# Preparation work moved from the GpSimd queue to ScalarE, with edge splitting and the first TensorE batch reordered

A Trainium2 kernel in raw Bass, reviewed for correctness before it was run.

## The reference

~~~python
import numpy as np
import jax
import jax.numpy as jnp
def _softmax(x, axis=-1):
    return jax.nn.softmax(x, axis=axis)
def _gelu(x):
    return jax.nn.gelu(x, approximate=True)
def _silu(x):
    return jax.nn.silu(x)
def _sigmoid(x):
    return jax.nn.sigmoid(x)
def _layernorm(x, axis=-1, eps=1e-05):
    m = jnp.mean(x, axis=axis, keepdims=True)
    v = jnp.var(x, axis=axis, keepdims=True)
    return (x - m) / jnp.sqrt(v + eps)
def _scatter_add(tgt, idx, src, axis=0):
    return tgt.at[idx].add(src)
def _segment_sum(src, seg, n):
    return jax.ops.segment_sum(src, seg, n)
kernel_name = 'mk_gnn_preln_d1_gnn_r8_056af2'
def setup_inputs(seed: int=0):
    np.random.seed(seed)
    _w = jnp.asarray
    def _rec_inputs():
        import jax
        import jax.numpy as jnp
        _gk = jax.random.key(seed)
        x = -0.000202 + 1 * jax.random.normal(jax.random.fold_in(_gk, 1), (6250, 128), jnp.float32)
        _s = jax.random.randint(jax.random.fold_in(_gk, 2), (50000,), 0, 6250, jnp.int32)
        _d = jax.random.randint(jax.random.fold_in(_gk, 3), (50000,), 0, 6250, jnp.int32)
        _loop = jnp.arange(6250, dtype=jnp.int32)
        src = jnp.concatenate([_s, _d, _loop])
        dst = jnp.concatenate([_d, _s, _loop])
        _o = jnp.argsort(dst, stable=True)
        src = src[_o]
        dst = dst[_o]
        edge_attr_128 = -8.16379e-05 + 0.999858 * jax.random.normal(jax.random.fold_in(_gk, 12), (106250, 128), jnp.float32)
        return (x, src, dst, edge_attr_128)
    x, src, dst, edge_attr_128 = _rec_inputs()
    def _L0_gnn_setup():
        import jax, jax.numpy as jnp
        import numpy as np
        N_NODES = 6250
        N_EDGES = 100000
        NODE_DIM = 128
        EDGE_DIM = 128
        OUT_FEATS = 128
        key = jax.random.key(seed)
        k1, k2, k3, k4, k5, k6 = jax.random.split(key, 6)
        node_features = jax.random.normal(k1, (N_NODES, NODE_DIM), dtype=jnp.float32)
        edge_features = jax.random.normal(k2, (N_EDGES, EDGE_DIM), dtype=jnp.float32)
        src = jax.random.randint(k3, (N_EDGES,), 0, N_NODES, dtype=jnp.int32)
        dst = jax.random.randint(k4, (N_EDGES,), 0, N_NODES, dtype=jnp.int32)
        in_dim = 2 * NODE_DIM + EDGE_DIM
        W = jax.random.normal(k5, (OUT_FEATS, in_dim), dtype=jnp.float32) / np.sqrt(in_dim)
        b = jax.random.normal(k6, (OUT_FEATS,), dtype=jnp.float32) * 0.01
        return {'node_features': node_features, 'edge_features': edge_features, 'src': src, 'dst': dst, 'W': W, 'b': b}
    _L0_gnn_all = _L0_gnn_setup()
    _L0_gnn_in = {k: v for k, v in _L0_gnn_all.items() if k in ('W', 'b')}
    del _L0_gnn_all
    return {'x': x, 'src': src, 'dst': dst, 'edge_attr_128': edge_attr_128, 'L0_gnn_W': _L0_gnn_in['W'], 'L0_gnn_b': _L0_gnn_in['b']}
def reference(x, src, dst, edge_attr_128, L0_gnn_W, L0_gnn_b):
    import jax
    import jax.numpy as jnp
    def _L0_gnn_ref(node_features, edge_features, src, dst, W, b):
        import jax, jax.numpy as jnp
        import numpy as np
        N_NODES = 6250
        N_EDGES = 100000
        NODE_DIM = 128
        EDGE_DIM = 128
        OUT_FEATS = 128
        agg_src = jax.ops.segment_sum(node_features[src], dst, num_segments=N_NODES)
        agg_edge = jax.ops.segment_sum(edge_features, dst, num_segments=N_NODES)
        h = jnp.concatenate([node_features, agg_src, agg_edge], axis=1)
        h = h @ W.T + b
        return jax.nn.relu(h)
    h = jnp.maximum(_layernorm(x, axis=-1), 0.0)
    x = x + _L0_gnn_ref(h, edge_attr_128, src, dst, L0_gnn_W, L0_gnn_b)
    return x
_drawn_inputs = setup_inputs
def setup_inputs(seed=0):
    import zlib
    import numpy as np
    out = dict(_drawn_inputs(seed))
    spreads = {}
    factors = {'L0_gnn_b': 27.172}
    for name, (base, spread) in spreads.items():
        noise = np.random.default_rng([zlib.crc32(name.encode()), seed]).standard_normal(out[name].shape)
        drawn = base * np.exp(spread * noise) if base else spread * noise
        out[name] = jnp.asarray(drawn.astype(out[name].dtype))
    for name, factor in factors.items():
        out[name] = (out[name] * factor).astype(out[name].dtype)
    return out
~~~

## The kernel before

This version passed the check below.

Parts that the change does not touch are left out, as marked.

~~~python
import numpy as np
import concourse.bass as bass
import concourse.mybir as mybir
from concourse.alu_op_type import AluOpType as ALU
from contextlib import ExitStack
F32 = mybir.dt.float32
F16 = mybir.dt.float16
BF16 = mybir.dt.bfloat16
I32 = mybir.dt.int32
ACT = mybir.ActivationFunctionType
AX = mybir.AxisListType.X
P = 128
EPS = 1e-5
LO_SCALE = 2.0 ** 11
def build(nc, x, src, dst, edge_attr, w, b, out):
    nodes, feats = x.shape
    edges = src.shape[0]
    assert feats == P
    K = 5
    BATCH = K * P
    FULL = edges // BATCH
    TAIL = edges - FULL * BATCH
    assert 2 <= TAIL <= P and FULL % 2 == 0
    HALF = FULL // 2
    NB = FULL + 1
    ROWS2 = NB - P
    WIN = 48
    NG_ = 4
    NSEL = 4
    TILES = -(-nodes // P)
    LAST = nodes - (TILES - 1) * P
    CT = 7
    CHUNKS = TILES // CT
    assert TILES == CHUNKS * CT
    HALVES = [(0, 4), (4, CT)]
    HT = 4 * P
    COUNTED = HALF * BATCH
    GN = 10
    CW = TILES * GN
    BODY = 8
    PRE = HALF % BODY
    BODIES = HALF // BODY
    GPS = 4
    SB_STEPS = 4
    SB_GROUPS = GPS * SB_STEPS
    SBN = SB_GROUPS * GN
    GROUPS = BODIES * BODY * GPS
    SBS = GROUPS // SB_GROUPS
    SHIFT = 32
    UROWS = COUNTED // SHIFT
    UC = -(-UROWS // P)
    ULAST = UROWS - (UC - 1) * P
    GH = GROUPS // 2
    BIG = 1.0e6
    assert BODY == 2 * SB_STEPS and CW <= 512 and 2 * SBN <= 512 and PRE == 3
    WIDE = 448
    NWIDE = -(-nodes // WIDE)
    AGG = max(NWIDE * WIDE, nodes + WIN, TILES * P)
    assert AGG % 2 == 0 and CHUNKS == 7
    ctx = ExitStack()
    with ctx:
        def sb(name, shape, dt=F32):
            return ctx.enter_context(nc.sbuf_tensor(name, shape, dt))
        def pb(name):
            return ctx.enter_context(nc.psum_tensor(name, [P, 512], F32))
        def sem(name):
            return ctx.enter_context(nc.semaphore(name))
        h_dram = nc.dram_tensor("h_dram", [nodes, 2 * feats], F16, kind="Internal").ap()
        hx = sb("hx", [P, TILES, P])
        xh = sb("xh", [P, TILES * P])
        h16 = xh[:, :].bitcast(F16).rearrange("p (t a f) -> p t a f", a=2, t=TILES)
        x_again = xh[:, :].rearrange("p (t f) -> p t f", t=TILES)
        agg = sb("agg", [P, 2, AGG])
        w_sb = sb("w_sb", [P, 3, P])
        wT = sb("wT", [P, 3, P])
# ... lines 76 to 130 left out
        COUNTS = TILES * SBN
# ... lines 132 to 232 left out
        ADDS = adds_before(BODIES) + 2 + 1 + 4
        block = ctx.enter_context(nc.Block())
        @block.sync
        def _(sp):
            for o, (a, v) in enumerate(((2, dst), (0, src))):
                sp.dma_start(rows_i[:, a, :], v[0:P * BATCH].rearrange("(n e) -> n e", e=BATCH)).then_inc(s_rows[o], 16)
                sp.dma_start(rows_i[0:ROWS2 - 1, a + 1, :],
                             v[P * BATCH:FULL * BATCH].rearrange("(n e) -> n e", e=BATCH)).then_inc(s_rows[o], 16)
                sp.dma_start(rows_i[ROWS2 - 1:ROWS2, a + 1, 0:TAIL],
                             v[FULL * BATCH:edges].rearrange("(n e) -> n e", n=1)).then_inc(s_rows[o], 16)
                sp.dma_start(rows_i[ROWS2 - 1:ROWS2, a + 1, TAIL:BATCH],
                             v[(FULL - 1) * BATCH + TAIL:FULL * BATCH].rearrange("(n e) -> n e", n=1)).then_inc(s_rows[o], 16)
                if o == 0:
                    for c in range(2, CHUNKS):
                        sp.dma_start(hx[:, c * CT:c * CT + full_tiles(c), :],
                                     node_tiles(x, c * CT, c * CT + full_tiles(c))).then_inc(s_x[c], 16)
                    sp.wait_ge(s_xpad, 1)
                    sp.dma_start(hx[0:LAST, TILES - 1, :], x[(TILES - 1) * P:nodes, :]).then_inc(s_x[CHUNKS - 1], 16)
            sp.dma_start(w_sb[:, :, :].rearrange("o c f -> o (c f)"), w).then_inc(s_w, 16)
            sp.dma_start(b_row[0:1, :], b.rearrange("(o f) -> o f", o=1)).then_inc(s_w, 16)
            sp.wait_ge(s_ffill, 1)
            for a, v in ((1, dst), (0, src)):
                sp.dma_start(uv_i[:, a, 0:UC - 1, :],
                             bass.AP(v.tensor, v.offset, [[SHIFT, P], [SHIFT * P, UC - 1], [1, P]])).then_inc(s_uv, 16)
                sp.dma_start(uv_i[0:ULAST, a, UC - 1, :],
                             bass.AP(v.tensor, v.offset + SHIFT * P * (UC - 1), [[SHIFT, ULAST], [1, P]])).then_inc(s_uv, 16)
            for a, v in ((0, src), (1, dst)):
                sp.dma_start(tail_i[0:TAIL, a:a + 1], v[FULL * BATCH:edges].rearrange("(e o) -> e o", o=1)).then_inc(s_tail_i, 16)
# ... lines 261 to 265 left out
            for c in range(CHUNKS):
                sp.wait_ge(s_lo, c + 1)
                t0, t1 = c * CT, c * CT + full_tiles(c)
                sp.dma_start(node_tiles(h_dram, t0, t1),
                             h16[:, t0:t1, :, :].rearrange("p t a f -> p t (a f)")).then_inc(s_hstored, 16)
            sp.dma_start(h_dram[(TILES - 1) * P:nodes, :],
                         h16[0:LAST, TILES - 1, :, :].rearrange("p a f -> p (a f)")).then_inc(s_hstored, 16)
            for i in range(2, PRE):
                sp.wait_ge(s_eused, i - 1)
# ... lines 275 to 291 left out
            for c in range(CHUNKS):
                for a in range(2):
                    sp.wait_ge(s_fo[a], c + 1)
                t0, t1 = c * CT, c * CT + full_tiles(c)
                sp.dma_start(node_tiles(out, t0, t1), hx[:, t0:t1, :]).then_inc(s_out, 16)
            sp.dma_start(out[(TILES - 1) * P:nodes, :], hx[0:LAST, TILES - 1, :]).then_inc(s_out, 16)
            sp.wait_ge(s_out, 16 * (CHUNKS + 1))
        @block.gpsimd
        def _(pool):
            pool.memset(ident[:, :], 0.0).then_inc(s_zero, 1)
            pool.memset(ones[:, :], 1.0).then_inc(s_const, 1)
            pool.wait_ge(s_zero, 1)
            pool.affine_select(out=ident[:, :], in_=ident[:, :], compare_op=ALU.not_equal, fill=1.0, base=0,
                               pattern=[[-1, P]], channel_multiplier=1).then_inc(s_const, 1)
            pool.iota(iota_i[:, :], pattern=[[1, 512]], base=0, channel_multiplier=0).then_inc(s_iota, 1)
            pool.iota(part_i[:, :], pattern=[[0, 1]], base=0, channel_multiplier=1).then_inc(s_iota, 1)
            pool.memset(ones16[:, :], 1.0).then_inc(s_const, 1)
            pool.memset(ones_bf[:, :], 1.0).then_inc(s_const, 1)
            def zero_sums(q):
                pool.memset(agg[:, q // 2, q % 2 * (AGG // 2):(q % 2 + 1) * (AGG // 2)], 0.0).then_inc(s_const, 1)
            for o, a in enumerate((2, 0)):
                if o:
                    zero_sums(0)
                pool.wait_ge(s_rows[o], 16 * 4)
                for z in range(2):
                    n = (P, ROWS2)[z]
                    pool.tensor_copy(out=rows[0:n, a + z, :], in_=rows_i[0:n, a + z, :]).then_inc(s_rowsf, 1)
            for c in range(CHUNKS):
                pool.wait_ge(s_h, c + 1)
                pool.tensor_copy(out=h16[:, c * CT:(c + 1) * CT, 0, :], in_=hx[:, c * CT:(c + 1) * CT, :]).then_inc(s_hi, 1)
                if c < 3:
                    zero_sums(c + 1)
                else:
                    if c == 3:
                        pool.wait_ge(s_tr, 2)
                    pool.wait_ge(s_half_i, c - 2)
                    pool.tensor_copy(out=parts[:, c - 3, :, :], in_=half_i).then_inc(s_parts, 1)
            def gather(rows_, dest, index, done):
                pool.indirect_dma_start(out=dest, out_offset=None, in_=h_dram,
                                        in_offset=bass.IndirectOffsetOnAxis(ap=index, axis=0)).then_inc(done, 16)
            def gather_batch(slot, done):
                for k in range(K):
                    gather(P, gathered[:, slot, k, :, :].rearrange("p a f -> p (a f)"), idx_now[:, slot, k:k + 1], done)
            pool.wait_ge(s_hstored, 16 * (CHUNKS + 1))
            for i in range(PRE):
                pool.wait_ge(s_idx, i + 1)
                gather_batch(i % NG_, s_gath[i % NG_])
            with pool.Fori(0, BODIES) as m:
                for st in range(BODY):
                    pool.wait_ge(s_idx, step_of(m, st) + 1)
                    pool.sem_inc(s_go, 1)
                    gather_batch((PRE + st) % NG_, s_gath[(PRE + st) % NG_])
            pool.wait_ge(s_tail_i, 32)
            pool.wait_ge(s_step, HALF - NG_ + 1)
            gather(TAIL, gathered[0:TAIL, HALF % NG_, 0, :, :].rearrange("p a f -> p (a f)"), tail_i[0:TAIL, 0:1], s_gtail)
            pool.wait_ge(s_flag, 1)
            flag = pool.value_load(flag_i[0:1, 0:1], min_val=0, max_val=1)
            with pool.If(flag != 0):
                with pool.Fori(0, FULL) as n:
                    pool.wait_ge(s_gidx, n + 1)
                    pool.sem_inc(s_go, 1)
                    gather_batch(0, s_gg)
                pool.wait_ge(s_ga, FULL * NWIDE + 1)
                gather(TAIL, gathered[0:TAIL, 0, 0, :, :].rearrange("p a f -> p (a f)"), tail_i[0:TAIL, 0:1], s_gg)
        @block.scalar
        def _(act):
            for c in range(2):
                act.dma_start(hx[:, c * CT:(c + 1) * CT, :], node_tiles(x, c * CT, (c + 1) * CT)).then_inc(s_x[c], 16)
            def deviation(c):
                t = slice(c * CT, (c + 1) * CT)
                act.wait_ge(s_var, c + 1)
                nc.scalar.activation(std[:, t], mv[:, t, 1], ACT.Sqrt, bias=eps[:, :]).then_inc(s_std, 1)
            def h_of(c):
                act.wait_ge(s_norm, c + 1)
                for t in range(c * CT, (c + 1) * CT):
                    last = nc.scalar.activation(hx[:, t, :], hx[:, t, :], ACT.Relu, bias=shift[:, t:t + 1],
                                                scale=rstd[:, t:t + 1])
                last.then_inc(s_h, 1)
            def low_part(c):
                act.wait_ge(s_rest, c + 1)
                nc.scalar.activation(h16[:, c * CT:(c + 1) * CT, 1, :],
                                     h_rest[:, c % 2, :].rearrange("p (t f) -> p t f", t=CT),
                                     ACT.Copy, scale=LO_SCALE).then_inc(s_lo, 1)
            def copy_hT(c):
                for a, (t0, t1) in enumerate(HALVES):
                    n = (t1 - t0) * P
                    act.wait_ge(s_hT, 2 * c + a + 1)
                    nc.scalar.copy(hT[:, a, 0:n], half[a][:, 0:n]).then_inc(s_hTc, 1)
            def copy_node_part(c):
                act.wait_ge(s_rest, c + 1)
                for a, (t0, t1) in enumerate(HALVES):
                    n = (t1 - t0) * P
                    act.wait_ge(s_u, 2 * c + a + 1)
                    nc.scalar.copy(hx[:, c * CT + t0:c * CT + t1, :].rearrange("p t f -> p (t f)"),
                                   half[a][:, 0:n]).then_inc(s_uc, 1)
            deviation(0)
            for c in range(CHUNKS + 2):
                if c + 1 < CHUNKS:
                    deviation(c + 1)
                if c < CHUNKS:
                    h_of(c)
                if c >= 2:
                    copy_node_part(c - 2)
                if 1 <= c <= CHUNKS:
                    low_part(c - 1)
                if c == 1:
                    act.wait_ge(s_wTp, 1)
                    nc.scalar.copy(wT[:, :, :].rearrange("f c o -> f (c o)"), half[1][:, 0:3 * P]).then_inc(s_wT, 1)
                if 1 <= c <= CHUNKS:
                    copy_hT(c - 1)
                if c == 2:
                    act.wait_ge(s_tr, 2)
                    for bank, (k0, k1) in zip(spread, ((0, 3), (3, K))):
                        nc.scalar.copy(idx[:, k0:k1, :], bank[0][:, 0:(k1 - k0) * NB].rearrange("p (k n) -> p k n", n=NB)
                                       ).then_inc(s_idxc, 1)
            def stage(i, slot):
                nc.scalar.copy(idx_now[:, slot, :],
                               idx[:, :, bass.ds(i + HALF, 1)].rearrange("p k o -> p (k o)")).then_inc(s_idx, 1)
            def half_onehots(i, slot):
                act.wait_ge(s_hot, i + 1)
                nc.scalar.copy(onehot16[:, slot, 0, :, :], onehot[:, slot, 1, :, :])
                nc.scalar.activation(onehot16[:, slot, 1, :, :], onehot[:, slot, 1, :, :], ACT.Copy,
                                     scale=1.0 / LO_SCALE).then_inc(s_hot16, 1)
            act.wait_ge(s_idxc, 2)
            for i in range(PRE + 1):
                stage(i, i % NG_)
            for i in range(PRE):
                half_onehots(i, i % 2)
            def act_step(m, st):
                i, slot = step_of(m, st), st // SB_STEPS
                first_body = isinstance(m, int) and m == 0
                act.wait_ge(s_step, i + 2 - NG_)
                stage(i + 1, (PRE + st + 1) % NG_)
                if st % SB_STEPS == 0 and not first_body:
                    act.wait_ge(s_sums, 2 * m + slot - 1)
                for r in range(GPS):
                    n = GPS * (st % SB_STEPS) + r
                    act.wait_ge(s_cnt, m * (BODY * GPS) + (GPS * st + r + 1))
                    nc.scalar.copy(counts[slot][:, :, n * GN:(n + 1) * GN],
                                   cnt[r % 2][:, 0:CW].rearrange("p (a d) -> p a d", d=GN)).then_inc(s_cntc, 1)
# ... lines 432 to 434 left out
            with act.Fori(1, BODIES) as m:
                for st in range(BODY):
                    act_step(m, st)
            act.wait_ge(s_sums, SBS)
            for c in range(CHUNKS):
                t0, t1 = c * CT, c * CT + full_tiles(c)
                act.dma_start(x_again[:, t0:t1, :], node_tiles(x, t0, t1)).then_inc(s_xagain[c], 16)
            act.dma_start(x_again[0:LAST, TILES - 1, :], x[(TILES - 1) * P:nodes, :]).then_inc(s_xagain[CHUNKS - 1], 16)
            act.wait_ge(s_flag, 1)
            flag = act.value_load(flag_i[0:1, 0:1], min_val=0, max_val=1)
            with act.If(flag != 0):
                with act.Fori(0, FULL) as n:
                    act.wait_ge(s_ga, n * NWIDE + 1)
                    nc.scalar.copy(idx_now[:, 0, :], idx[:, :, bass.ds(n, 1)].rearrange("p k o -> p (k o)")).then_inc(s_gidx, 1)
        @block.vector
        def _(dve):
            steps = [0]
            def then(ins):
                steps[0] += 1
                ins.then_inc(s_dve, 1)
                dve.wait_ge(s_dve, steps[0])
            nc.vector.memset(hx[:, TILES - 1, :], 0.0).then_inc(s_xpad, 1)
            nc.vector.memset(uv_i[:, :, UC - 1, :], 0).then_inc(s_ffill, 1)
            then(nc.vector.memset(eps[:, :], EPS))
            def split_bias():
# ... lines 460 to 471 left out
            def find_windows():
                dve.wait_ge(s_rowsf, 2)
                nr = (P, ROWS2)
                for a in range(2):
                    nc.vector.tensor_reduce(lo[0:nr[a], a:a + 1], rows[0:nr[a], 2 + a, :], AX, ALU.min)
                    last = nc.vector.tensor_reduce(hi[0:nr[a], a:a + 1], rows[0:nr[a], 2 + a, :], AX, ALU.max)
                then(last)
                dve.wait_ge(s_const, 3)
                for a in range(2):
                    nc.vector.tensor_scalar(diag[0:nr[a], a, 0:nr[a]], ident[0:nr[a], 0:nr[a]], lo[0:nr[a], a:a + 1], None,
# ... lines 482 to 488 left out
            def use_windows():
                dve.wait_ge(s_base, 1)
                nc.vector.tensor_copy(base[:, :], half[0][:, 0:NB])
                nc.vector.tensor_copy(base_i[0:1, :], half[0][0:1, 0:NB])
                then(nc.vector.tensor_copy(flag_w[0:1, 0:1], half[0][0:1, NB:NB + 1]))
                dve.wait_ge(s_tr, 1)
                for bank, (k0, k1) in zip(spread, ((0, 3), (3, K))):
                    nc.vector.tensor_tensor(rel[:, k0:k1, :], bank[1][:, 0:(k1 - k0) * NB].rearrange("p (k n) -> p k n", n=NB),
                                            base[:, :].unsqueeze(1).broadcast_to([P, k1 - k0, NB]),
                                            ALU.subtract).then_inc(s_trc, 1)
                dve.wait_ge(s_trc, 2)
                dve.wait_ge(s_tail_i, 32)
                nc.vector.tensor_tensor(tail_rel[0:TAIL, :], tail_i[0:TAIL, 1:2], base[0:TAIL, FULL:NB], ALU.subtract)
                for i in range(2):
                    make_onehot(i, i)
            def find_starts():
                dve.wait_ge(s_uv, 64)
                nc.vector.tensor_copy(row0[:, :], uv_i[:, 1, :, 0])
                nc.vector.tensor_scalar(first[:, :], iota[:, 0:GROUPS], float(GN), None, ALU.mult)
                then(nc.vector.tensor_scalar(part32[:, :], part[:, :], float(SHIFT), None, ALU.mult))
                then(nc.vector.tensor_scalar(beyond[:, :], iota[:, 0:P], part32[:, 0:1],
                                             float(COUNTED - SHIFT * P * (UC - 1)), ALU.add, ALU.is_ge))
                then(nc.vector.scalar_tensor_tensor(out=row0[:, UC - 1:UC], in0=beyond[:, 0:1], scalar=BIG,
                                                    in1=row0[:, UC - 1:UC], op0=ALU.mult, op1=ALU.add))
                for c in range(UC):
                    if c >= 2:
                        dve.wait_ge(s_gtu, c - 1)
                    nc.vector.tensor_scalar(first_gt[:, c % 2, :], first[:, :], row0[:, c:c + 1], None,
                                            ALU.is_gt).then_inc(s_gt, 1)
            def split_edges(n):
                v, o = divmod(n, 2)
                if n == 0:
                    dve.wait_ge(s_uv, 64)
                else:
                    dve.wait_ge(s_parts, n)
                shift_, op = ((7, ALU.arith_shift_right), (P - 1, ALU.bitwise_and))[o]
                nc.vector.tensor_scalar(half_i, uv_i[:, v, :, :], shift_, None, op).then_inc(s_half_i, 1)
            dve.wait_ge(s_iota, 2)
            nc.vector.tensor_copy(iota[:, :], iota_i[:, :])
            nc.vector.tensor_copy(iota16[:, :], iota_i[:, :])
            then(nc.vector.tensor_copy(part[:, :], part_i[:, :]))
            for c in range(CHUNKS + 2):
                if c < CHUNKS:
                    dve.wait_ge(s_x[c], 16 if c < CHUNKS - 1 else 32)
                    for t in range(CT):
                        last = nc.vector.bn_stats(stats[:, t, :], hx[:, c * CT + t, :])
                    then(last)
                    for t in range(CT):
                        last = nc.vector.bn_aggr(mv[:, c * CT + t, :], stats[:, t, :])
                    last.then_inc(s_var, 1)
                    dve.wait_ge(s_var, c + 1)
                if 1 <= c <= CHUNKS:
                    t = slice((c - 1) * CT, c * CT)
                    dve.wait_ge(s_std, c)
                    then(nc.vector.reciprocal(rstd[:, t], std[:, t]))
                    nc.vector.scalar_tensor_tensor(out=shift[:, t], in0=mv[:, t, 0], scalar=-1.0, in1=rstd[:, t],
                                                   op0=ALU.mult, op1=ALU.mult).then_inc(s_norm, 1)
                if c >= 2:
                    n = c - 2
                    dve.wait_ge(s_hi, n + 1)
                    if n >= 2:
                        dve.wait_ge(s_lo, n - 1)
                    nc.vector.scalar_tensor_tensor(
                        out=h_rest[:, n % 2, :].rearrange("p (t f) -> p t f", t=CT),
                        in0=h16[:, n * CT:(n + 1) * CT, 0, :], scalar=-1.0, in1=hx[:, n * CT:(n + 1) * CT, :],
                        op0=ALU.mult, op1=ALU.add).then_inc(s_rest, 1)
                if c == 1:
                    find_windows()
                if c == 2:
                    split_bias()
                    use_windows()
                if 3 <= c < 7:
                    split_edges(c - 3)
                if c == 6:
                    find_starts()
            dve.wait_ge(s_start, 1)
            t_start = t_a[:, :, :].rearrange("p j g -> p (j g)")
            then(nc.vector.tensor_scalar(t_start, sums[0][:, 0:GROUPS], -1.0, 0.0, ALU.add, ALU.max))
            for j in range(2):
                last = nc.vector.tensor_scalar(start[:, j, :], t_start, part[:, 0:1], float(j * P // SHIFT),
                                               ALU.subtract, ALU.add)
            then(last)
            dve.wait_ge(s_parts, 4)
            then(nc.vector.scalar_tensor_tensor(out=parts[:, 2, UC - 1, :], in0=beyond[:, :], scalar=float(P),
                                                in1=parts[:, 2, UC - 1, :], op0=ALU.mult, op1=ALU.add))
            for hh in range(2):
                g = slice(hh * GH, (hh + 1) * GH)
                for c in range(UC):
                    n = hh * UC + c
                    if n >= NSEL:
                        dve.wait_ge(s_selu, n + 1 - NSEL)
                    nc.vector.tensor_scalar(select[:, n % NSEL, :, :], start[:, :, g], float(c * P), None,
                                            ALU.is_equal).then_inc(s_sel, 1)
                dve.wait_ge(s_selu, (hh + 1) * UC)
                tile_, lane_, dhi, dlo = (z[:, 0:2 * GH].rearrange("p (j g) -> p j g", j=2) for z in chosen)
                nc.vector.tensor_copy(lane[:, :, g], lane_)
                nc.vector.tensor_copy(t_b[:, :, :], dlo)
                then(nc.vector.tensor_copy(key[:, :, g], tile_))
                nc.vector.scalar_tensor_tensor(out=t_a[:, :, :], in0=dhi, scalar=float(P), in1=t_b[:, :, :],
                                               op0=ALU.mult, op1=ALU.add).then_inc(s_keyread, 1)
                dve.wait_ge(s_keyread, hh + 1)
                then(nc.vector.tensor_tensor(t_a[:, :, :], t_a[:, :, :],
                                             first[:, g].unsqueeze(1).broadcast_to([P, 2, GH]), ALU.subtract))
# ... lines 592 to 597 left out
                then(nc.vector.scalar_tensor_tensor(out=t_a[:, :, :], in0=t_a[:, :, :], scalar=1.0,
                                                    in1=t_b[:, :, :], op0=ALU.add, op1=ALU.mult))
                nc.vector.tensor_scalar(key[:, :, g], t_a[:, :, :], -1.0, None, ALU.add).then_inc(s_keys, 1)
            dve.wait_ge(s_keys, 2)
            dve.wait_ge(s_total, 1)
            then(nc.vector.tensor_copy(flag_c[0:1, 0:1], half[0][0:1, 0:1]))
            then(nc.vector.tensor_scalar(flag_c[0:1, 0:1], half[0][0:1, 1:2], flag_c[0:1, 0:1], float(COUNTED),
                                         ALU.add, ALU.not_equal))
            then(nc.vector.tensor_tensor(flag_c[0:1, 0:1], flag_c[0:1, 0:1], flag_w[0:1, 0:1], ALU.add))
            nc.vector.tensor_scalar(flag_i[0:1, 0:1], flag_c[0:1, 0:1], 1.0, None, ALU.min).then_inc(s_flag, 1)
            def add_window(n, slot, col, before):
                at = dve.value_load(base_i[0:1, bass.ds(n, 1)], min_val=0, max_val=nodes - 1)
                dve.wait_ge(s_add, before)
                a = 2 if col else 1
                nc.vector.tensor_tensor(agg[:, 0:a, bass.ds(at, WIN)], agg[:, 0:a, bass.ds(at, WIN)],
                                        acc[slot][:, col:col + a * WIN].rearrange("p (a w) -> p a w", a=a),
                                        ALU.add).then_inc(s_add, 1)
            def add_step(i, slot, before):
                dve.wait_ge(s_step, i + 1)
                add_window(i, slot, 0, before)
                add_window(i + HALF, slot, WIN, before + 1)
            def add_superblock(n, slot, before):
                dve.wait_ge(s_sums, n + 1)
                dve.wait_ge(s_add, before)
                at = agg[:, 1, bass.ds(n * SBN, SBN)]
                nc.vector.scalar_tensor_tensor(out=at, in0=sums[slot][:, SBN:2 * SBN], scalar=1.0 / LO_SCALE, in1=at,
                                               op0=ALU.mult, op1=ALU.add).then_inc(s_add, 1)
                dve.wait_ge(s_add, before + 1)
                nc.vector.tensor_tensor(at, at, sums[slot][:, 0:SBN], ALU.add).then_inc(s_add, 1)
            dve.wait_ge(s_const, 8)
            add_step(0, 0, 0)
            make_onehot(2, 0)
            add_step(1, 1, 2)
            def dve_step(m, st):
                i = step_of(m, st)
                first_body = isinstance(m, int) and m == 0
                before = adds_after(m, st - 1)
                if st % SB_STEPS == 0 and not first_body:
                    slot = st // SB_STEPS
                    add_superblock(2 * m + (slot - 2), slot, before)
                    before = before + 2
                for r in range(GPS):
                    g = m * (BODY * GPS) + (GPS * st + r)
                    if not (first_body and st == 0):
                        dve.wait_ge(s_cnt, g + (1 - GPS))
                    for j in range(2):
# ... lines 644 to 663 left out
            nc.vector.tensor_scalar(onehot16[0:TAIL, slot, 1, 0, :], onehot[0:TAIL, slot, 0, 0, :], 1.0 / LO_SCALE,
                                    None, ALU.mult).then_inc(s_hot, 1)
            add_step(HALF - 1, (HALF - 1) % 2, done)
            add_superblock(SBS - 2, SBS % 2, done + 2)
# ... lines 668 to 673 left out
            with dve.If(flag != 0):
                nc.vector.memset(agg[:, :, :], 0.0).then_inc(s_ga, 1)
                def wide_sums(ks, windows, targets):
                    with dve.Fori(0, NWIDE) as j:
# ... lines 678 to 690 left out
                with dve.Fori(0, FULL) as n:
                    dve.wait_ge(s_ga, n * NWIDE + 1)
                    nc.vector.tensor_scalar(left[:, :], rel[:, :, bass.ds(n, 1)].rearrange("p k o -> p (k o)"),
                                            base[:, bass.ds(n, 1)], None, ALU.add).then_inc(s_gl, 1)
                    dve.wait_ge(s_gg, (16 * K) * n + 16 * K)
                    nc.vector.scalar_tensor_tensor(out=whole, in0=gathered[:, 0, :, 1, :], scalar=1.0 / LO_SCALE,
# ... lines 697 to 705 left out
            for c in range(CHUNKS):
                dve.wait_ge(s_xagain[c], 16 if c < CHUNKS - 1 else 32)
                for a, (t0, t1) in enumerate(HALVES):
                    n = (t1 - t0) * P
                    o = hx[:, CT * c + t0:CT * c + t1, :].rearrange("p t f -> p (t f)")
                    xs = x_again[:, CT * c + t0:CT * c + t1, :].rearrange("p t f -> p (t f)")
                    dve.wait_ge(s_fp, 2 * c + a + 1)
                    nc.vector.tensor_tensor(o, o, half[a][:, 0:n], ALU.add).then_inc(s_ft, 1)
                    dve.wait_ge(s_ft, 2 * c + a + 1)
                    nc.vector.scalar_tensor_tensor(out=o, in0=o, scalar=0.0, in1=xs, op0=ALU.max,
                                                   op1=ALU.add).then_inc(s_fo[a], 1)
        @block.tensor
        def _(pe):
            nr = (P, ROWS2)
            pe.wait_ge(s_const, 3)
            for o, v in enumerate((1, 0)):
                pe.wait_ge(s_rowsf, 2 * o + 2)
                for bank, (k0, k1) in zip(spread, ((0, 3), (3, K))):
                    for k in range(k0, k1):
                        for a in range(2):
                            c0 = (k - k0) * NB + a * P
                            last = nc.tensor.transpose(
                                bank[v][:, c0:c0 + nr[a]],
                                rows[0:nr[a], 2 * v + a, :].rearrange("n (p k) -> n k p", k=K)[:, k, :],
                                ident[0:nr[a], 0:nr[a]])
                last.then_inc(s_tr, 1)
                if o == 0:
                    pe.wait_ge(s_diag, 1)
# ... lines 734 to 737 left out
                    nc.tensor.matmul(half[0][:, NB:NB + 1], ones[0:ROWS2, :], wide_span[0:ROWS2, 1:2], start=False,
                                     stop=True).then_inc(s_base, 1)
            pe.wait_ge(s_w, 32)
            for c in range(3):
# ... lines 742 to 745 left out
            pe.wait_ge(s_bparts, 1)
            pe.wait_ge(s_const, 5)
            for c in range(CHUNKS):
                pe.wait_ge(s_h, c + 1)
                for a, (t0, t1) in enumerate(HALVES):
                    if c:
                        pe.wait_ge(s_uc, 2 * c + a - 1)
                    for t in range(t0, t1):
                        last = nc.tensor.transpose(half[a][:, (t - t0) * P:(t - t0 + 1) * P], hx[:, c * CT + t, :],
# ... lines 755 to 767 left out
                if c == 4:
                    pe.wait_ge(s_idxc, 2)
                    pe.wait_ge(s_trc, 2)
                    for c in range(UC):
                        pe.wait_ge(s_gt, c + 1)
                        last = nc.tensor.matmul(sums[0][:, 0:GROUPS], ones16[:, :], first_gt[:, c % 2, :], start=(c == 0),
                                                stop=(c == UC - 1))
                        last.then_inc(s_gtu if c < UC - 1 else s_start, 1)
            def products(out_, rows_, left_, right):
                for k in range(len(left_)):
                    last = nc.tensor.matmul(out_, left_[k][0:rows_], right[k][0:rows_], start=(k == 0),
                                            stop=(k == len(left_) - 1))
                return last
            def by_k(v):
                return [v[:, k, :] for k in range(K)]
            for hh in range(2):
                if hh:
                    pe.wait_ge(s_keyread, 1)
                for c in range(UC):
                    pe.wait_ge(s_sel, hh * UC + c + 1)
                    for v in range(4):
                        last = nc.tensor.matmul(chosen[v][:, 0:2 * GH], parts[:, v, c, :],
                                                select[:, (hh * UC + c) % NSEL, :, :].rearrange("p j g -> p (j g)"),
                                                start=(c == 0), stop=(c == UC - 1))
                    last.then_inc(s_selu, 1)
            pe.wait_ge(s_keys, 2)
            pe.wait_ge(s_uc, 2 * CHUNKS)
            nc.tensor.matmul(half[0][:, 0:2], ones[:, :], seen[:, :], start=True, stop=True).then_inc(s_total, 1)
            def sum_step(i, slot, gslot, fill, gfill):
                pe.wait_ge(s_edge[slot], 16 * fill + 16)
                pe.wait_ge(s_hot, i + 1)
                for g in range(2):
                    last = products(acc[slot][:, g * WIN:(g + 1) * WIN], P, by_k(edge_rows[:, slot, g, :, :]),
                                    by_k(onehot[:, slot, g, :, :]))
                last.then_inc(s_eused, 1)
                pe.wait_ge(s_gath[gslot], (16 * K) * gfill + 16 * K)
                pe.wait_ge(s_hot16, i + 1)
                products(acc[slot][:, 2 * WIN:3 * WIN], P,
                         [gathered[:, gslot, k, a, :] for k in range(K) for a in range(2)],
                         [onehot16[:, slot, a, k, :] for k in range(K) for a in range(2)]).then_inc(s_step, 1)
            for i in range(PRE):
                if i == 2:
                    pe.wait_ge(s_add, 2)
                sum_step(i, i % 2, i % NG_, i // 2, i // NG_)
            pe.wait_ge(s_lo, CHUNKS)
            def sum_superblock(slot, part, a0, a1):
                for a in range(a0, a1):
                    last = nc.tensor.matmul(sums[slot][:, part * SBN:(part + 1) * SBN], h16[:, a, part, :],
                                            counts[slot][:, a, :], start=(a == 0), stop=(a == TILES - 1))
                return last
            QUARTERS = [(0, 0, (TILES + 1) // 2), (0, (TILES + 1) // 2, TILES),
                        (1, 0, (TILES + 1) // 2), (1, (TILES + 1) // 2, TILES)]
            def pe_step(m, st):
                i = step_of(m, st)
                first_body = isinstance(m, int) and m == 0
                def count(groups):
                    for r in groups:
# ... lines 825 to 834 left out
                if later or not first_body:
                    slot = 1 - later
                    if quarter == 0:
                        pe.wait_ge(s_cntc, m * (2 * SB_GROUPS) + SB_GROUPS * later)
                        if not first_body:
                            pe.wait_ge(s_add, adds_after(m, 0) - 2 if later else m * (2 * BODY + 4) - BODY)
                    last = sum_superblock(slot, *QUARTERS[quarter])
                    if quarter == SB_STEPS - 1:
# ... lines 843 to 894 left out
_INS = ["x", "src", "dst", "edge_attr_128", "L0_gnn_W", "L0_gnn_b"]
def kernel(**inputs):
# ... lines 897 to 900 left out
    for name in _INS:
        a = np.ascontiguousarray(inputs[name])
        arrays[f"in_{name}"] = a
        args.append(nc.dram_tensor(f"in_{name}", a.shape, mybir.dt.from_np(a.dtype), kind="ExternalInput").ap())
    shape = inputs["x"].shape
    args.append(nc.dram_tensor("result", shape, F32, kind="ExternalOutput").ap())
# ... lines 907 to 910 left out
~~~

## The change

The GpSimd engine now only builds constants, clears `agg` in one memset and issues gathers. ScalarE takes over the index-to-float copies, the fp16 high half of `h`, and the conversion of the split edge ids. VectorE masks the low bits of `uv_i` in place, so only the shifted half needs a staging buffer; the preparation for `find_starts` moves to chunk 3 to read `uv_i` first. TensorE runs batch 0 between the two halves of the selection products, to fill the time in which it would wait for VectorE.

~~~diff
--- before.py
+++ after.py
@@ -55,9 +55,9 @@
     assert BODY == 2 * SB_STEPS and CW <= 512 and 2 * SBN <= 512 and PRE == 3
     WIDE = 448
     NWIDE = -(-nodes // WIDE)
     AGG = max(NWIDE * WIDE, nodes + WIN, TILES * P)
-    assert AGG % 2 == 0 and CHUNKS == 7
+    assert CHUNKS == 7
     ctx = ExitStack()
     with ctx:
         def sb(name, shape, dt=F32):
             return ctx.enter_context(nc.sbuf_tensor(name, shape, dt))
@@ -306,27 +306,9 @@
             pool.iota(iota_i[:, :], pattern=[[1, 512]], base=0, channel_multiplier=0).then_inc(s_iota, 1)
             pool.iota(part_i[:, :], pattern=[[0, 1]], base=0, channel_multiplier=1).then_inc(s_iota, 1)
             pool.memset(ones16[:, :], 1.0).then_inc(s_const, 1)
             pool.memset(ones_bf[:, :], 1.0).then_inc(s_const, 1)
-            def zero_sums(q):
-                pool.memset(agg[:, q // 2, q % 2 * (AGG // 2):(q % 2 + 1) * (AGG // 2)], 0.0).then_inc(s_const, 1)
-            for o, a in enumerate((2, 0)):
-                if o:
-                    zero_sums(0)
-                pool.wait_ge(s_rows[o], 16 * 4)
-                for z in range(2):
-                    n = (P, ROWS2)[z]
-                    pool.tensor_copy(out=rows[0:n, a + z, :], in_=rows_i[0:n, a + z, :]).then_inc(s_rowsf, 1)
-            for c in range(CHUNKS):
-                pool.wait_ge(s_h, c + 1)
-                pool.tensor_copy(out=h16[:, c * CT:(c + 1) * CT, 0, :], in_=hx[:, c * CT:(c + 1) * CT, :]).then_inc(s_hi, 1)
-                if c < 3:
-                    zero_sums(c + 1)
-                else:
-                    if c == 3:
-                        pool.wait_ge(s_tr, 2)
-                    pool.wait_ge(s_half_i, c - 2)
-                    pool.tensor_copy(out=parts[:, c - 3, :, :], in_=half_i).then_inc(s_parts, 1)
+            pool.memset(agg[:, :, :], 0.0).then_inc(s_const, 1)
             def gather(rows_, dest, index, done):
                 pool.indirect_dma_start(out=dest, out_offset=None, in_=h_dram,
                                         in_offset=bass.IndirectOffsetOnAxis(ap=index, axis=0)).then_inc(done, 16)
             def gather_batch(slot, done):
@@ -356,8 +338,13 @@
         @block.scalar
         def _(act):
             for c in range(2):
                 act.dma_start(hx[:, c * CT:(c + 1) * CT, :], node_tiles(x, c * CT, (c + 1) * CT)).then_inc(s_x[c], 16)
+            def float_rows(o, a):
+                act.wait_ge(s_rows[o], 16 * 4)
+                for z in range(2):
+                    n = (P, ROWS2)[z]
+                    nc.scalar.copy(rows[0:n, a + z, :], rows_i[0:n, a + z, :]).then_inc(s_rowsf, 1)
             def deviation(c):
                 t = slice(c * CT, (c + 1) * CT)
                 act.wait_ge(s_var, c + 1)
                 nc.scalar.activation(std[:, t], mv[:, t, 1], ACT.Sqrt, bias=eps[:, :]).then_inc(s_std, 1)
@@ -366,8 +353,10 @@
                 for t in range(c * CT, (c + 1) * CT):
                     last = nc.scalar.activation(hx[:, t, :], hx[:, t, :], ACT.Relu, bias=shift[:, t:t + 1],
                                                 scale=rstd[:, t:t + 1])
                 last.then_inc(s_h, 1)
+                act.wait_ge(s_h, c + 1)
+                nc.scalar.copy(h16[:, c * CT:(c + 1) * CT, 0, :], hx[:, c * CT:(c + 1) * CT, :]).then_inc(s_hi, 1)
             def low_part(c):
                 act.wait_ge(s_rest, c + 1)
                 nc.scalar.activation(h16[:, c * CT:(c + 1) * CT, 1, :],
                                      h_rest[:, c % 2, :].rearrange("p (t f) -> p t f", t=CT),
@@ -383,8 +372,13 @@
                     n = (t1 - t0) * P
                     act.wait_ge(s_u, 2 * c + a + 1)
                     nc.scalar.copy(hx[:, c * CT + t0:c * CT + t1, :].rearrange("p t f -> p (t f)"),
                                    half[a][:, 0:n]).then_inc(s_uc, 1)
+            def convert_parts(v):
+                for o in range(2):
+                    act.wait_ge(s_half_i, 2 * (1 - v) + o + 1)
+                    nc.scalar.copy(parts[:, 2 * v + o, :, :], (half_i, uv_i[:, v, :, :])[o]).then_inc(s_parts, 1)
+            float_rows(0, 2)
             deviation(0)
             for c in range(CHUNKS + 2):
                 if c + 1 < CHUNKS:
                     deviation(c + 1)
@@ -394,8 +388,9 @@
                     copy_node_part(c - 2)
                 if 1 <= c <= CHUNKS:
                     low_part(c - 1)
                 if c == 1:
+                    float_rows(1, 0)
                     act.wait_ge(s_wTp, 1)
                     nc.scalar.copy(wT[:, :, :].rearrange("f c o -> f (c o)"), half[1][:, 0:3 * P]).then_inc(s_wT, 1)
                 if 1 <= c <= CHUNKS:
                     copy_hT(c - 1)
@@ -403,8 +398,10 @@
                     act.wait_ge(s_tr, 2)
                     for bank, (k0, k1) in zip(spread, ((0, 3), (3, K))):
                         nc.scalar.copy(idx[:, k0:k1, :], bank[0][:, 0:(k1 - k0) * NB].rearrange("p (k n) -> p k n", n=NB)
                                        ).then_inc(s_idxc, 1)
+                if c in (4, 6):
+                    convert_parts(int(c == 4))
             def stage(i, slot):
                 nc.scalar.copy(idx_now[:, slot, :],
                                idx[:, :, bass.ds(i + HALF, 1)].rearrange("p k o -> p (k o)")).then_inc(s_idx, 1)
             def half_onehots(i, slot):
@@ -500,30 +497,31 @@
                 dve.wait_ge(s_tail_i, 32)
                 nc.vector.tensor_tensor(tail_rel[0:TAIL, :], tail_i[0:TAIL, 1:2], base[0:TAIL, FULL:NB], ALU.subtract)
                 for i in range(2):
                     make_onehot(i, i)
-            def find_starts():
+            def prepare_starts():
                 dve.wait_ge(s_uv, 64)
                 nc.vector.tensor_copy(row0[:, :], uv_i[:, 1, :, 0])
                 nc.vector.tensor_scalar(first[:, :], iota[:, 0:GROUPS], float(GN), None, ALU.mult)
                 then(nc.vector.tensor_scalar(part32[:, :], part[:, :], float(SHIFT), None, ALU.mult))
                 then(nc.vector.tensor_scalar(beyond[:, :], iota[:, 0:P], part32[:, 0:1],
                                              float(COUNTED - SHIFT * P * (UC - 1)), ALU.add, ALU.is_ge))
                 then(nc.vector.scalar_tensor_tensor(out=row0[:, UC - 1:UC], in0=beyond[:, 0:1], scalar=BIG,
                                                     in1=row0[:, UC - 1:UC], op0=ALU.mult, op1=ALU.add))
+            def find_starts():
                 for c in range(UC):
                     if c >= 2:
                         dve.wait_ge(s_gtu, c - 1)
                     nc.vector.tensor_scalar(first_gt[:, c % 2, :], first[:, :], row0[:, c:c + 1], None,
                                             ALU.is_gt).then_inc(s_gt, 1)
-            def split_edges(n):
-                v, o = divmod(n, 2)
-                if n == 0:
-                    dve.wait_ge(s_uv, 64)
-                else:
-                    dve.wait_ge(s_parts, n)
-                shift_, op = ((7, ALU.arith_shift_right), (P - 1, ALU.bitwise_and))[o]
-                nc.vector.tensor_scalar(half_i, uv_i[:, v, :, :], shift_, None, op).then_inc(s_half_i, 1)
+            def split_edges(v):
+                dve.wait_ge(s_uv, 64)
+                if v == 0:
+                    dve.wait_ge(s_parts, 1)
+                nc.vector.tensor_scalar(half_i, uv_i[:, v, :, :], 7, None, ALU.arith_shift_right).then_inc(s_half_i, 1)
+                dve.wait_ge(s_half_i, 3 - 2 * v)
+                nc.vector.tensor_scalar(uv_i[:, v, :, :], uv_i[:, v, :, :], P - 1, None,
+                                        ALU.bitwise_and).then_inc(s_half_i, 1)
             dve.wait_ge(s_iota, 2)
             nc.vector.tensor_copy(iota[:, :], iota_i[:, :])
             nc.vector.tensor_copy(iota16[:, :], iota_i[:, :])
             then(nc.vector.tensor_copy(part[:, :], part_i[:, :]))
@@ -556,10 +554,13 @@
                     find_windows()
                 if c == 2:
                     split_bias()
                     use_windows()
-                if 3 <= c < 7:
-                    split_edges(c - 3)
+                if c == 3:
+                    prepare_starts()
+                    split_edges(1)
+                if c == 5:
+                    split_edges(0)
                 if c == 6:
                     find_starts()
             dve.wait_ge(s_start, 1)
             t_start = t_a[:, :, :].rearrange("p j g -> p (j g)")
@@ -623,9 +624,9 @@
                 nc.vector.scalar_tensor_tensor(out=at, in0=sums[slot][:, SBN:2 * SBN], scalar=1.0 / LO_SCALE, in1=at,
                                                op0=ALU.mult, op1=ALU.add).then_inc(s_add, 1)
                 dve.wait_ge(s_add, before + 1)
                 nc.vector.tensor_tensor(at, at, sums[slot][:, 0:SBN], ALU.add).then_inc(s_add, 1)
-            dve.wait_ge(s_const, 8)
+            dve.wait_ge(s_const, 5)
             add_step(0, 0, 0)
             make_onehot(2, 0)
             add_step(1, 1, 2)
             def dve_step(m, st):
@@ -779,21 +780,8 @@
                                             stop=(k == len(left_) - 1))
                 return last
             def by_k(v):
                 return [v[:, k, :] for k in range(K)]
-            for hh in range(2):
-                if hh:
-                    pe.wait_ge(s_keyread, 1)
-                for c in range(UC):
-                    pe.wait_ge(s_sel, hh * UC + c + 1)
-                    for v in range(4):
-                        last = nc.tensor.matmul(chosen[v][:, 0:2 * GH], parts[:, v, c, :],
-                                                select[:, (hh * UC + c) % NSEL, :, :].rearrange("p j g -> p (j g)"),
-                                                start=(c == 0), stop=(c == UC - 1))
-                    last.then_inc(s_selu, 1)
-            pe.wait_ge(s_keys, 2)
-            pe.wait_ge(s_uc, 2 * CHUNKS)
-            nc.tensor.matmul(half[0][:, 0:2], ones[:, :], seen[:, :], start=True, stop=True).then_inc(s_total, 1)
             def sum_step(i, slot, gslot, fill, gfill):
                 pe.wait_ge(s_edge[slot], 16 * fill + 16)
                 pe.wait_ge(s_hot, i + 1)
                 for g in range(2):
@@ -804,9 +792,23 @@
                 pe.wait_ge(s_hot16, i + 1)
                 products(acc[slot][:, 2 * WIN:3 * WIN], P,
                          [gathered[:, gslot, k, a, :] for k in range(K) for a in range(2)],
                          [onehot16[:, slot, a, k, :] for k in range(K) for a in range(2)]).then_inc(s_step, 1)
-            for i in range(PRE):
+            for hh in range(2):
+                if hh:
+                    sum_step(0, 0, 0, 0, 0)
+                    pe.wait_ge(s_keyread, 1)
+                for c in range(UC):
+                    pe.wait_ge(s_sel, hh * UC + c + 1)
+                    for v in range(4):
+                        last = nc.tensor.matmul(chosen[v][:, 0:2 * GH], parts[:, v, c, :],
+                                                select[:, (hh * UC + c) % NSEL, :, :].rearrange("p j g -> p (j g)"),
+                                                start=(c == 0), stop=(c == UC - 1))
+                    last.then_inc(s_selu, 1)
+            pe.wait_ge(s_keys, 2)
+            pe.wait_ge(s_uc, 2 * CHUNKS)
+            nc.tensor.matmul(half[0][:, 0:2], ones[:, :], seen[:, :], start=True, stop=True).then_inc(s_total, 1)
+            for i in range(1, PRE):
                 if i == 2:
                     pe.wait_ge(s_add, 2)
                 sum_step(i, i % 2, i % NG_, i // 2, i // NG_)
             pe.wait_ge(s_lo, CHUNKS)
~~~

## The check

The check is the build for the chip, then a run in the instruction-level simulator with its race detector on. The run must end, and the outputs must be finite and agree with the reference within bounds. The ways it can end:

A. it passes
B. a data race: two accesses to the same memory (SBUF, PSUM or DRAM) that nothing orders, a PSUM bank conflict among them
C. a semaphore race: a wait that different increments can meet, or an increment or clear that is not ordered with a wait and can change what the wait sees
D. deadlock or hang: instructions wait on each other for ever, whether the build finds the cycle, the simulator stops, or the run times out
E. NaN or inf turns up in an output or on the way
F. wrong values: finite, but they differ from the reference by more than the check allows
G. a read of memory that was never written or still holds another tile's data, or an access out of bounds
H. the build refuses the kernel: no space, an operand or instruction that the hardware rules do not allow, or a check of the builder such as low-precision accumulation
I. the chip stops the program with an error

## The review, before the run

**Batch 0 inside the selection loop.** `sum_step(0, 0, 0, 0, 0)` now runs before `pe.wait_ge(s_keyread, 1)`, while VectorE may still be reading `chosen` for hh=0. It writes only `acc[0][:, 0:144]`. This is safe only if `acc[0]` is not one of the four `chosen` banks, and the definition is not shown. `half` seems excluded from `chosen`, because the wait for `s_uc` comes only after the loop. `sums` and `cnt` can supply all four banks. If `acc[0]` also served as a spread bank, TensorE already waited for `s_idxc` and `s_trc` at c==4. This is the place that deserves the least trust.

**Can batch 0 deadlock there?**
- It needs `s_edge[0]`, `s_hot` 1, `s_hot16` 1 and `s_gath[0]` 80.
- The gathers need `s_hstored` 128 and `s_idx` 1. These come from ScalarE's `low_part(6)` and `stage(0)`, which need from TensorE nothing after its chunk loop, already finished.
- `s_hot` 1 comes from VectorE at c==2. Nothing visible needs hh=1.
- The arguments match the old i=0, and the loop continues from 1.

**`s_const`.** `ones`, `ident`, `ones16`, `ones_bf` and `agg` give 5. VectorE's wait goes from 8 to 5, and TensorE's existing wait for 5 is still met. The waits for 3 still cover `ident`. `agg` is cleared whole before `add_step(0, 0, 0)`.

**`s_rowsf`.** ScalarE gives 1 and 2 before `deviation(0)`, then 3 and 4 in c==1. That is before `act.wait_ge(s_wTp, 1)`, whose TensorE work follows the wait for `s_rowsf` 4, so there is no cycle. In c==1, `low_part(0)` needs `s_rest` 1, which VectorE gives at c==2 before `use_windows`.

**`s_hi`.** ScalarE waits for `s_h` c+1, so the fp16 copy sees finished Relu output. VectorE waits for `s_hi` n+1 as before. `copy_node_part` overwrites `hx` only after `s_rest`.

**`half_i`, `uv_i`, `parts`.**
- v=1: the shift gives `s_half_i` 1, VectorE waits for 1, and the in-place mask gives 2.
- `convert_parts(1)` waits for 1 and 2, writes `parts` 2 and 3, and gives `s_parts` 1 and 2.
- v=0: VectorE waits for `s_parts` 1, so `half_i` has been consumed. `s_half_i` reaches 3, VectorE waits for `3 - 2 * v` = 3, and the mask gives 4.
- `convert_parts(0)` waits for 3 and 4, writes `parts` 0 and 1, and `s_parts` ends at 4, which VectorE awaits.
- `row0` copies unmasked `uv_i[:, 1, :, 0]` in `prepare_starts`, before the mask, closed by `then`.

**The chunk 5 wait.** VectorE blocks on `s_parts` 1 at c=5 until ScalarE ends c=4. ScalarE's c=4 needs `s_var` 6, `s_norm` 5 and `s_rest` 4, all issued earlier in VectorE's c=5. It also needs `s_hT` 8, from TensorE c=3, which needs `s_uc` 5 and 6, given earlier in ScalarE's own c=4. There is no cycle. `find_starts` at c=6 meets TensorE's c==4 block as before.

**Shared storage.** The removed GpSimd wait for `s_tr` 2 before `parts` suggests that `parts` overlays `rows`. ScalarE waits for `s_tr` 2 at c==2, before `convert_parts` at c==4, so this is covered. If `half_i` overlaid `rows_i`, the c==3 write would not be ordered after `float_rows(1, 0)`, since `s_hi` 2 now precedes it. Nothing shown says that it does. Gathers follow `low_part(6)`, after every ScalarE read of `half_i` and `uv_i`.

**Numerics.** Node ids below 6250 are exact in fp32, and the split values, at most 127, are exact in a 16-bit float. ScalarE computes in fp32, as its skill page states. The high-half rounding is repaired by `h_rest`.

**Build.** The removed assertion `AGG % 2 == 0` is no longer needed. No new storage appears, and `sum_step` is defined before its first use.

Chances: A 78%, B 9%, C 2%, D 4%, E 1%, F 2%, G 1%, H 2%, I 1%.

Forecast: A.

## The result

The version passed the check.

## An earlier try

An earlier version of this change deadlocked:

~~~text
DeadlockException: Deadlock detected!
simulate(): machine quiescent with 45 timeline(s) still parked — deadlock:
  core 0 I-1258: parked on SemWait { wait: SyncWait { sync_type: semaphore, id: 124, ant_name: Some("std_ready"), wait_mode: sem_ge_imm, wait_value: Some(4), wait_reg: None }, receive_overhead_ns: 7 }
  core 0 I-1260: parked on DeviceAcquire { device: Engine { engine: DVE, component: WAIT_STAGE }, role: OTHER, parts: DeviceParts { mask: 65535, mode: 0 } }
  core 0 I-1262: parked on DeviceAcquire { device: Engine { engine: DVE, component: WAIT_STAGE }, role: OTHER, parts: DeviceParts { mask: 65535, mode: 0 } }
  core 0 I-242: parked on SemWait { wait: SyncWait { sync_type: semaphore, id: 130, ant_name: Some("h_stored"), wait_mode: sem_ge_imm, wait_value: Some(128), wait_reg: None }, receive_overhead_ns: 8 }
  core 0 I-3372: parked on DeviceAcquire { device: Engine { engine: PE, component: WAIT_STAGE }, role: OTHER, parts: DeviceParts { mask: 65535, mode: 0 } }
  core 0 I-3372: parked on SemWait { wait: SyncWait { sync_type: semaphore, id: 116, ant_name: Some("rows_as_float"), wait_mode: sem_ge_imm, wait_value: Some(4), wait_reg: None }, receive_overhead_ns: 29 }
[cut]
~~~

From that version to this one:

~~~diff
--- before.py
+++ after.py
@@ -383,24 +383,23 @@
                 if c + 1 < CHUNKS:
                     deviation(c + 1)
                 if c < CHUNKS:
                     h_of(c)
                 if c >= 2:
                     copy_node_part(c - 2)
                 if 1 <= c <= CHUNKS:
                     low_part(c - 1)
                 if c == 1:
+                    float_rows(1, 0)
                     act.wait_ge(s_wTp, 1)
                     nc.scalar.copy(wT[:, :, :].rearrange("f c o -> f (c o)"), half[1][:, 0:3 * P]).then_inc(s_wT, 1)
                 if 1 <= c <= CHUNKS:
                     copy_hT(c - 1)
-                if c == 1:
-                    float_rows(1, 0)
                 if c == 2:
                     act.wait_ge(s_tr, 2)
                     for bank, (k0, k1) in zip(spread, ((0, 3), (3, K))):
                         nc.scalar.copy(idx[:, k0:k1, :], bank[0][:, 0:(k1 - k0) * NB].rearrange("p (k n) -> p k n", n=NB)
                                        ).then_inc(s_idxc, 1)
                 if c in (4, 6):
                     convert_parts(int(c == 4))
             def stage(i, slot):
                 nc.scalar.copy(idx_now[:, slot, :],
~~~

## Which parts matter

Each of these was run through the same check:

- the change without its part at lines 59 to 328 (from `assert AGG % 2 == 0 and CHUNKS == 7`) of the kernel before: failed with a data race ("RaceCondition: Single-core race (core 0) / READ(region) without proper synchronization with prior op WRITE(region) which is Activation instruction #3, but this READ is only synchronized with Activation instructions through #0. / Prior Instruction I-536 : ACT TensorCopy wait:S[dst_rows_loaded]>=64 out=[dt.float32@region_set+6272:[[8320, 128], [1, 640]]] in=[dt.int32@region_set+6272:[[8320, 128], [1, 640]]]  update:S[rows_as_float]++1")
- the change without its part at lines 518 to 561 (from `def split_edges(n):`) of the kernel before: deadlocked ("DeadlockException: Deadlock detected! / simulate(): machine quiescent with 61 timeline(s) still parked — deadlock: /   core 0 I-1254: parked on SemWait { wait: SyncWait { sync_type: semaphore, id: 120, ant_name: Some("edge_parts_ready"), wait_mode: sem_ge_imm, wait_value: Some(1), wait_reg: None }, receive_overhead_ns: 7 }")
- the change without its part at lines 627 to 808 (from `dve.wait_ge(s_const, 8)`) of the kernel before: deadlocked ("DeadlockException: Deadlock detected! / simulate(): machine quiescent with 17 timeline(s) still parked — deadlock: /   core 0 I-1458: parked on SemWait { wait: SyncWait { sync_type: semaphore, id: 112, ant_name: Some("consts_ready"), wait_mode: sem_ge_imm, wait_value: Some(8), wait_reg: None }, receive_overhead_ns: 11 }")

## Why

**Index rows on ScalarE.** The earlier try shows that their place in the queue decides.
- In ScalarE's chunk 1 it had `act.wait_ge(s_wTp, 1)` first and `float_rows(1, 0)` after `copy_hT(0)`.
- TensorE waits for `s_rowsf` 4 before it reaches the weight work behind `pe.wait_ge(s_w, 32)`. The lines that raise `s_wTp` are left out; they fit there.
- So ScalarE waited for TensorE, and TensorE for a ScalarE copy further down the same queue. The dump has TensorE parked on `rows_as_float` 4.
- It also has VectorE parked on `std_ready` 4. That is the wait in its chunk 4, fed by `deviation(3)`, which ScalarE issues at the top of its chunk 2. ScalarE was therefore not past chunk 1. Its own entry is cut.

With `float_rows(1, 0)` first, the waits ahead of it in chunk 1 are fed by VectorE, apart from `s_h` 2, which ScalarE's own Relu calls raise. The last is `s_rest` 1 for `low_part(0)`, which VectorE gives in chunk 2 before `use_windows`.

**One owner of the rows.** With the old GpSimd block kept beside the new copies, the run raced. The trace gives the ScalarE copy the same region as input and output, int32 in and float32 out, so `rows` and `rows_i` share bytes. Two engines were then converting one buffer, and `s_rowsf` had two sources. The text does not name the reader that raced. In the final version only ScalarE raises `s_rowsf`, from 1 to 4 in queue order.

**Split edges.** With the old `split_edges` and its call sites, VectorE waits for `s_parts` 1 in chunk 4.
- The increment now comes from `convert_parts(1)`, at the end of ScalarE's chunk 4.
- That chunk begins with `deviation(5)`, which waits for `s_var` 6. VectorE gives it in chunk 5, after the wait it is parked on. The run deadlocked on `edge_parts_ready` 1.

The new code makes that wait in `split_edges(0)`, in chunk 5. By then VectorE has issued `s_var` 6, `s_norm` 5 and `s_rest` 4, which, with `s_half_i` 2 from chunk 3, is what ScalarE's chunk 4 needs from VectorE. Calling `split_edges(0)` in chunk 4 would close the same cycle (not run).

The in-place mask holds by counts. The shift raises `s_half_i` to 1 for v=1 and to 3 for v=0. VectorE waits for `3 - 2 * v`, the same values, before it overwrites `uv_i`. ScalarE reads the masked half at 2 and 4. `prepare_starts()` copies the unmasked `uv_i[:, 1, :, 0]` into `row0` before `split_edges(1)`. Left in `find_starts` at chunk 6, it would have read seven-bit remainders (not run).

**Constants.** `ones`, the `affine_select`, `ones16`, `ones_bf` and one `agg` memset make five increments. With `dve.wait_ge(s_const, 8)` kept, the run parked on `consts_ready` 8. The new wait for 5 matches, and the fifth increment is the `agg` memset, so the sums are zero before `add_step(0, 0, 0)`.

**High half of h.** `act.wait_ge(s_h, c + 1)` stands between the Relu calls and the fp16 copy on the same engine. VectorE still waits for `s_hi` before it subtracts.

**Batch 0 between the selection halves.** Its operands depend on `s_edge[0]`, `s_hstored`, `s_idx`, `s_hot` and `s_hot16`, and in the lines shown none of these needs the second half. The later loop starts at 1, so each batch runs once. The passing run found no race or conflict.

**Not settled.** The definitions of `acc`, `chosen` and `half_i` are left out, so why batch 0 and the `half_i` writes are clear of other buffers rests on the passing run. The run without lines 627 to 808 reverted the TensorE order along with the count, and stopped on the count. No run tested the new order by itself.

## On a chip

The pass does not show that ScalarE's int32 to float32 conversion over its own bytes, or its fp16 rounding, behaves the same on a chip; nothing shown covers this. The "PSUM — Partial Sum Buffer" page of the Trainium skill says that two engines on one bank and quadrant at once raise an error and that colliding reads return wrong data, so batch 0 running beside VectorE's reads of `chosen` also rests on bank assignments in code that is left out.

## The review in hindsight

The forecast was right. Two steps decided it, and the runs bear both out. One was "That is before `act.wait_ge(s_wTp, 1)`, whose TensorE work follows the wait for `s_rowsf` 4, so there is no cycle": the earlier try had the call below that wait and deadlocked with TensorE parked on `rows_as_float` 4. The other was "The chunk 5 wait", which listed what ScalarE's chunk 4 needs, found VectorE's part already issued and TensorE's part free of a cycle. The run with the old `split_edges` put the same wait one chunk earlier and deadlocked. For `s_const`, the run that kept the wait for 8 shows that the count no longer reaches 8, and the passing run shows that it reaches 5.

Two places were left open, and the review said so: the banks behind `acc[0]` and `chosen`, and a possible overlay of `half_i` on `rows_i`. The lines that would settle them are left out; the passing run with the race detector reported neither. The review did not say that `rows` and `rows_i` share bytes, which only the trace showed.

## What to carry to other kernels

When work moves from one engine's queue to another, place each moved instruction among the waits already in the new queue. For every wait above it, check that the engine which satisfies that wait does not first need the moved instruction, directly or through another engine. In chunked pipelines, also compare which chunk each side is in, because a wait one chunk too early can close a cycle. Recount every semaphore whose source moved or was merged, and remove the old producer in the same change.
